# A change to a kernel

A Trainium2 kernel in raw Bass. Each change is traced through the code before it is run; then its result is given, and at the end why.

## The inputs

The reference program's inputs, by name, type and shape:

~~~text
L0_attn_a_x: float32 [4, 1024, 128]
L0_attn_a_Wq: float32 [128, 128]
L0_attn_a_Wk: float32 [128, 128]
L0_attn_a_Wv: float32 [128, 128]
L0_attn_a_Wo: float32 [128, 128]
L0_attn_b_Wq: float32 [128, 128]
L0_attn_b_bq: float32 [128]
L0_attn_b_Wk: float32 [128, 128]
L0_attn_b_bk: float32 [128]
L0_attn_b_Wv: float32 [128, 128]
L0_attn_b_bv: float32 [128]
L0_attn_b_Wa: float32 [16, 128]
L0_attn_b_ba: float32 [16]
L0_attn_b_Wb: float32 [16, 128]
L0_attn_b_bb: float32 [16]
L0_attn_b_conv_q: float32 [128, 1, 4]
L0_attn_b_conv_k: float32 [128, 1, 4]
L0_attn_b_conv_v: float32 [128, 1, 4]
L0_attn_b_Wo: float32 [128, 128]
L0_attn_b_bo: float32 [128]
L0_ffn_gate_w: float32 [128, 8]
L0_ffn_w1: float32 [8, 128, 256]
L0_ffn_w2: float32 [8, 256, 128]
L0_ffn_w3: float32 [8, 128, 256]
~~~

## The kernel

This version passes the check below. Parts that the changes do not touch are left out, as marked.

~~~python
from contextlib import ExitStack
import concourse.bass as bass
from concourse import mybir
F32 = mybir.dt.float32
BF16 = mybir.dt.bfloat16
ALU = mybir.AluOpType
ACT = mybir.ActivationFunctionType
AX = mybir.AxisListType
P = 128
H = 16
D = P // H
B = 4
S = 1024
N = B * S
NT = N // P
TB = S // P
CH = 512
NC_ = N // CH
CT = CH // P
LN_EPS = 1e-5
L2_EPS = 1e-6
NPART = 3
# ... lines 23 to 26 left out
GH = 4
NQ = H // GH
E, F = 8, 256
MF = F // P
VW = D + 1
class Count:
    def __init__(self, eng, sem, start=0):
        self.eng, self.sem, self.n = eng, sem, start
    def done(self, ins):
        ins.then_inc(self.sem, 1)
        self.n = self.n + 1
        self.eng.wait_ge(self.sem, self.n)
def wait_used(eng, sem, value):
    if not (isinstance(value, int) and value <= 0):
        eng.wait_ge(sem, value)
# ... lines 42 to 50 left out
class Mem:
    def __init__(self, nc, ctx, phase):
        self.nc, self.ctx, self.phase, self.used = nc, ctx, phase, []
    def sb(self, name, shape, dt=F32):
        return self.ctx.enter_context(self.nc.sbuf_tensor(f"{self.phase}_{name}", shape, dt))
    def ps(self, name, shape, dt=F32):
        return self.ctx.enter_context(self.nc.psum_tensor(f"{self.phase}_{name}", shape, dt))
    def sem(self, name):
        s = self.ctx.enter_context(self.nc.semaphore(f"{self.phase}_{name}"))
        self.used.append(s)
        return s
    def sems(self, name, n):
        return [self.sem(f"{name}{i}") for i in range(n)]
# ... lines 64 to 78 left out
def load_and_turn_weights(nc, g, ins):
    with ExitStack() as ctx:
# ... lines 81 to 96 left out
        s_chain = m.sem("chain")
# ... lines 98 to 120 left out
        def _(pool):
# ... lines 122 to 127 left out
            pool.affine_select(out=g.ident[:, :], in_=g.ident[:, :], compare_op=ALU.not_equal, fill=1.0,
                               base=0, pattern=[[-1, P]], channel_multiplier=1).then_inc(s_id, 1)
            for d in range(D):
                for i, w in enumerate([D / (D - 1), 1.0 / (D - 1)]):
                    v = g.varsel[:, i, 32 * i:32 * i + H]
                    pool.wait_ge(s_sel, 2 * d + i)
                    pool.affine_select(out=v, in_=v, compare_op=ALU.not_equal, fill=w, base=-H * d,
                                       pattern=[[-1, H]], channel_multiplier=1).then_inc(s_sel, 1)
# ... lines 136 to 160 left out
def bn_stats_of(nc, g, tile):
    if isinstance(tile, int):
        return nc.vector.bn_stats(g.stats[:, tile, :], g.x[:, tile, :])
    one = bass.ds(tile, 1)
    return nc.vector.bn_stats(g.stats[:, one, :].rearrange("p o s -> p (o s)"),
                              g.x[:, one, :].rearrange("p o c -> p (o c)"))
# ... lines 167 to 176 left out
        s_chain = m.sem("chain")
# ... lines 178 to 202 left out
def project_qkv(nc, g, scr):
    with ExitStack() as ctx:
# ... lines 205 to 216 left out
        s_xn = m.sems("xn", 2)
        s_turn = m.sems("turned", 2)
        s_xnT = m.sems("xnT", 2)
        s_proj = [m.sems(f"proj_{w}", 2) for w in "qk"]
        s_v = m.sems("v", 2)
        s_vout = m.sems("v_out", 2)
        s_sq = [m.sems(f"square_{w}", 2) for w in "qk"]
        s_p1 = [m.sems(f"part1_{w}", 2) for w in "qk"]
        s_r = [m.sems(f"rest_{w}", 2) for w in "qk"]
        s_p2 = [m.sems(f"part2_{w}", 2) for w in "qk"]
        s_p3 = [m.sems(f"part3_{w}", 2) for w in "qk"]
        s_var = m.sems("var", 2)
        s_v1 = m.sems("vpart1_", 2)
        s_vr = m.sems("vrest", 2)
        s_v2 = m.sems("vpart2_", 2)
        s_v3 = m.sems("vpart3_", 2)
        s_out = m.sems("stored", 2)
# ... lines 234 to 237 left out
        def _(pool):
            pool.memset(g.v1[:, :, :, D:VW], 1.0).then_inc(s_ones, 1)
            n = 1
            for op in (*g.q_op, *g.k_op):
                pool.wait_ge(s_ones, n)
                pool.memset(op[64:P, :, :].bitcast(mybir.dt.uint32), 0).then_inc(s_ones, 1)
# ... lines 244 to 249 left out
        def _(act):
            def normalise(i, p):
                wait_used(act, s_turn[p], i)
                for t in range(CT):
                    tile = (2 * i + p) * CT + t
                    ins = act.activation(xn[:, p, t, :], g.x[:, bass.ds(tile, 1), :], ACT.Identity,
                                         bias=g.nmr[:, bass.ds(tile, 1)], scale=g.rstd[:, bass.ds(tile, 1)])
                ins.then_inc(s_xn[p], 1)
            normalise(0, 0)
            def body(i, last):
                for p in range(2):
# ... lines 261 to 263 left out
                    for w in range(2):
# ... lines 265 to 267 left out
                        act.activation(parts[w][:, p, 0, :], ps_qk[w][p][:, :], ACT.Copy).then_inc(s_p1[w][p], 1)
                    for w in range(2):
                        act.wait_ge(s_r[w][p], i + 1)
                        act.activation(parts[w][:, p, 1, :], rest[w][:, p, :], ACT.Copy).then_inc(s_p2[w][p], 1)
                    act.wait_ge(s_var[p], i + 1)
                    act.activation(vparts[:, p, 0, :], ps_var[0:48, :], ACT.Copy).then_inc(s_v1[p], 1)
                    act.wait_ge(s_vr[p], i + 1)
                    act.activation(vparts[:, p, 1, :], vrest[:, p, :], ACT.Copy).then_inc(s_v2[p], 1)
            chunk_pairs(act, body)
        @block.tensor
        def _(pe):
            def turn(i, p):
                pe.wait_ge(s_xn[p], i + 1)
# ... lines 281 to 364 left out
def load_terms(sp, g, scr, b, s, i):
    heads, tok, row = slice(s * GH, (s + 1) * GH), slice(b * S, (b + 1) * S), i * NPART * K1
# ... lines 367 to 375 left out
STEPS = GH * TB
STRIP = 32
def attend(nc, g, scr):
    with ExitStack() as ctx:
# ... lines 380 to 466 left out
        def _(pe):
            def scores_for_max(b, s, a, k):
# ... lines 469 to 475 left out
                for c in range(P // STRIP):
                    at = qt * P + c * STRIP
# ... lines 478 to 482 left out
            def scores_for_prob(b, s, j):
                u = NQ * b + s
                half, kt, h = j // STEPS, j % STEPS // GH, j % GH
# ... lines 486 to 489 left out
                for c in range(P // STRIP):
                    at = kt * P + c * STRIP
# ... lines 492 to 494 left out
            def pv(b, s, v, part):
                u = NQ * b + s
                half, kt = v // TB, v % TB
# ... lines 498 to 512 left out
            def combine(b, s, half):
                u = NQ * b + s
                pe.wait_ge(s_acc, 2 * u + half + 1)
# ... lines 516 to 519 left out
            def turn_max(b, s):
# ... lines 521 to 524 left out
                pe.transpose(ps_acc[0][0:STEPS, 0:P], negmax[:, s % 2, :], g.ident[:, :]).then_inc(s_nmT, 1)
# ... lines 526 to 557 left out
        def _(act):
            def copy_acc(b, s, half, part):
                u = NQ * b + s
                if part == 0:
                    act.wait_ge(s_pv, 4 * TB * u + 2 * TB * (half + 1))
                    if not (b == 0 and s == 0):
                        act.wait_ge(s_comb, 2 * u + half - 1)
# ... lines 565 to 568 left out
            def take_max(u):
# ... lines 570 to 572 left out
                act.activation(nm_rows[:, :], ps_acc[0][0:STEPS, 0:P], ACT.Copy).then_inc(s_split, 1)
# ... lines 574 to 592 left out
        def _(dve):
# ... lines 594 to 600 left out
            def normalise(b, s, half):
                u = NQ * b + s
                dve.wait_ge(s_comb, 2 * u + half + 1)
                dve.reciprocal(rsum[:, half, :, :], comb[half][:, :, :, D]).then_inc(s_rsum, 1)
                dve.wait_ge(s_rsum, 2 * u + half + 1)
                tile = b * TB + half * CT
                out = g.o[:, tile:tile + CT, s * GH * D:(s + 1) * GH * D].rearrange("p t (g d) -> p t g d", g=GH)
                dve.tensor_tensor(out, comb[half][:, :, :, 0:D],
                                  rsum[:, half, :, :].unsqueeze(3).to_broadcast([P, CT, GH, D]),
                                  ALU.mult).then_inc(s_norm, 1)
# ... lines 611 to 627 left out
def project_out_a(nc, g, ins):
    with ExitStack() as ctx:
# ... lines 630 to 633 left out
        ps_y = [m.ps(f"ps_y{p}", [P, CH]) for p in range(2)]
# ... lines 635 to 648 left out
        def _(sp):
            for e in range(E):
                sp.dma_start(g.w_all[:, e, 0:F], ins["f_w1"][e]).then_inc(g.s_experts, 16)
                sp.dma_start(g.w_all[:, e, F:2 * F], ins["f_w3"][e]).then_inc(g.s_experts, 16)
                sp.dma_start(g.w_all[:, e, 2 * F:3 * F].rearrange("p (m c) -> p m c", m=MF),
                             ins["f_w2"][e].rearrange("(m p) c -> p m c", p=P)).then_inc(g.s_experts, 16)
        @block.scalar
        def _(act):
            def take_o(c):
                act.wait_ge(s_turn, c + 1)
                wait_used(act, s_y, c - 1)
                act.activation(oT[:, c % 2, :], ps_t[c % 2][:, :], ACT.Copy).then_inc(s_oT, 1)
            def take_x(c):
                act.wait_ge(s_xturn, c + 1)
                wait_used(act, s_log, c - 1)
                act.activation(xT[:, c % 2, :], ps_x[c % 2][:, :], ACT.Copy).then_inc(s_xT, 1)
# ... lines 665 to 713 left out
        def _(dve):
# ... lines 715 to 717 left out
            for c in range(NC_):
                dve.wait_ge(s_y, c + 1)
                xc = g.x[:, c * CT:(c + 1) * CT, :]
                dve.tensor_tensor(xc, xc, ps_y[c % 2][:, :].rearrange("p (t c) -> p t c", t=CT),
                                  ALU.add).then_inc(s_add, 1)
                dve.wait_ge(s_add, c + 1)
                for t in range(CT):
                    bn_stats_of(nc, g, c * CT + t)
            dve.wait_ge(s_log, NC_)
# ... lines 727 to 738 stand in the diff
    _, values = nc.values_load_multi_w_load_instructions(
        where, engines=[engine], min_val=0, max_val=max(NT * ROW, E * WE),
        skip_runtime_bounds_check_because="the plan is made of counts that the shapes bound")
    return values
def bounded(nc, value, low, high):
    return nc.s_assert_within(value, low, high,
                              skip_runtime_bounds_check_because="the plan is made of counts that the shapes bound")
def part_of(tile):
    return max(i for i in range(len(PARTS)) if PARTS[i] <= tile)
def moe(nc, g, ins, scr, phase, layer, norm_next, out=None):
    with ExitStack() as ctx:
        m = Mem(nc, ctx, phase)
        wall = g.w_all[:, :, :].rearrange("p e f -> p (e f)")
        xr = m.sb("xr", [P, NT, ROW])
# ... lines 753 to 758 left out
        earlier = m.sb("earlier", [P, P])
# ... lines 760 to 762 left out
        tile_back = m.sb("tile_back", [P, 1])
        unit = m.sb("unit", [P, NT])
        incid = m.sb("incid", [P, E, PAIRS])
        order = m.sb("order", [P, P])
        exp_f = m.sb("exp_f", [P, E])
        tile_b = m.sb("tile_b", [P, 1], BF16)
        exp_b = m.sb("exp_b", [P, E], BF16)
        left = m.sb("left", [P, NT, E])
        at = m.sb("at", [P, NT, E])
        hot = m.sb("hot", [P, 2, NT, E])
# ... lines 773 to 786 stand in the diff
        weight = m.sb("weight", [P, 2, NT])
        part = m.sb("part", [P, 2, NT, E])
        upper = m.sb("upper", [P, PAIRS])
        lower = m.sb("lower", [P, PAIRS])
        meets = m.sb("meets", [P, PAIRS])
        hits = m.sb("hits", [P, E, PAIRS])
        needed = m.sb("needed", [P, E])
        local = m.sb("local", [P, E])
        prefix = m.sb("prefix", [P, 1])
        upto = m.sb("upto", [P, E])
        turn_of = m.sb("turn_of", [P, E, P], BF16)
        w_f = m.sb("w_f", [1, NPASS])
        c_f = m.sb("c_f", [1, NPASS])
        row_at = m.sb("row_at", [1, NPASS], mybir.dt.int32)
# ... lines 801 to 818 stand in the diff
        s_var = m.sem("var")
        s_std = m.sem("std")
        s_nmr = m.sem("scales")
        s_xn = m.sem("xn")
        s_tables = m.sem("tables")
        s_incid = m.sem("incidence")
        s_earlier = m.sem("earlier")
        s_carry = m.sem("carry")
        s_clear = m.sem("cleared")
        s_chain = m.sem("route_chain")
        s_chosen = m.sem("chosen")
        s_pos = m.sem("positions")
        s_count = m.sem("tile_counts")
        s_prefix = m.sem("tile_prefix")
        s_turns = m.sem("pass_turns")
        s_passes = m.sem("passes")
        s_plan = m.sem("plan")
        s_gap = m.sem("gap")
        s_tanh = m.sem("tanh")
        s_weight = m.sem("weights_in_rows")
        s_ids = m.sem("ids_set")
        s_slot = m.sem("slots")
        s_scat, s_back = g.s_scat, g.s_back
        s_load = m.sems("tiles_loaded", len(PARTS) - 1)
        s_rid = m.sem("row_ids_loaded")
        s_gturn = m.sem("rows_turned")
        s_gT = m.sem("rowsT")
        s_wb = m.sem("weights_copied")
        s_up = m.sem("up")
        s_silu = m.sem("silu")
# ... lines 849 to 880 stand in the diff
            def count_up(t, **kw):
                return pool.iota(t, base=kw.get("base", 0), pattern=kw.get("pattern", [[0, 1]]),
                                 channel_multiplier=kw.get("lanes", 0), allow_small_or_imprecise_dtypes=True)
            count_up(rank[:, :], base=E, pattern=[[-1, E]]).then_inc(s_tables, 1)
            pool.memset(unit[:, :], 1.0).then_inc(s_tables, 1)
            pool.memset(earlier[:, :], 1.0).then_inc(s_earlier, 1)
# ... lines 887 to 894 stand in the diff
            pool.memset(carry[:, :, 0:1], 0.0).then_inc(s_carry, 1)
            count_up(tile_from[:, :], lanes=P).then_inc(s_tables, 1)
            count_up(tile_to[:, :], base=P, lanes=P).then_inc(s_tables, 1)
            pool.memset(incid[:, :, :], 0.0).then_inc(s_incid, 1)
            pool.wait_ge(s_incid, 1)
            for i in range(E - 1):
                pool.memset(incid[:, i, pairs_of(i)], 1.0).then_inc(s_incid, 1)
                for j, e in enumerate(range(E)[partners(i)]):
# ... lines 903 to 947 stand in the diff
                    mm = pe.matmul(ps_up[n % 3][:, i * P:(i + 1) * P], wbuf[:, n % 3, i * P:(i + 1) * P],
# ... lines 949 to 965 stand in the diff
            turn_rows(1)
            for n in range(NPASS):
                up(n, row)
                if n + 1 < NPASS:
# ... lines 970 to 976 stand in the diff
        @block.scalar
        def _(act):
            act.wait_ge(s_eps, 1)
# ... lines 980 to 993 stand in the diff
                return act.value_load(w_at[0:1, n:n + 1], min_val=0, max_val=(E - 1) * WE)
            def silu(n):
                act.wait_ge(s_up, n + 1)
                wait_used(act, s_h, n - 2)
                act.activation(gate[:, n % 3, :], ps_up[n % 3][:, 0:F], ACT.Silu).then_inc(s_silu, 1)
            act.wait_ge(g.s_experts, 16 * 3 * E)
            act.wait_ge(s_plan, 1)
            for n in range(3):
                copy_weights(n, start_of(n))
            for n in range(NPASS):
                if n + 3 < NPASS:
                    at0 = start_of(n + 3)
                silu(n)
                if n + 3 < NPASS:
                    copy_weights(n + 3, at0)
        @block.vector
        def _(dve):
            chain = Count(dve, s_chain)
            def also(op):
                op.then_inc(s_chain, 1)
                chain.n = chain.n + 1
# ... lines 1015 to 1028 left out
            def find_best():
                wide = lambda a: a.unsqueeze(2).to_broadcast([P, NT, E])
                ranks = rank[:, :].unsqueeze(1).to_broadcast([P, NT, E])
                for i, src in enumerate((g.raw[:, :, :], left[:, :, :])):
                    top, idx, is_top = best[:, i, :], index[:, i, :], hot[:, i, :, :]
                    chain.done(dve.tensor_reduce(top, src, AX.X, ALU.max))
                    chain.done(dve.tensor_tensor(at[:, :, :], src, wide(top), ALU.is_equal))
                    if i == 0:
                        dve.wait_ge(s_tables, 1)
                    chain.done(dve.tensor_tensor(at[:, :, :], at[:, :, :], ranks, ALU.mult))
                    chain.done(dve.tensor_reduce(idx, at[:, :, :], AX.X, ALU.max))
                    chain.done(dve.tensor_tensor(is_top, wide(idx), ranks, ALU.is_equal))
                    if i == 0:
                        chain.done(dve.scalar_tensor_tensor(out=left[:, :, :], in0=is_top, scalar=-3e38,
                                                            in1=src, op0=ALU.mult, op1=ALU.add))
                        scales()
                chain.done(dve.tensor_tensor(lead[:, :], best[:, 0, :], best[:, 1, :], ALU.subtract))
                dve.tensor_tensor(gap[:, 0, :], lead[:, :], g.rstd[:, :], ALU.mult)
                dve.scalar_tensor_tensor(out=gap[:, 1, :], in0=lead[:, :], scalar=-1.0, in1=g.rstd[:, :],
                                         op0=ALU.mult, op1=ALU.mult).then_inc(s_gap, 1)
                chain.done(dve.tensor_tensor(both[:, :, :], hot[:, 0, :, :], hot[:, 1, :, :], ALU.add))
# ... lines 1050 to 1060 stand in the diff
                chain.done(dve.tensor_tensor(part[:, :, :, :], hot[:, :, :, :],
                                             weight[:, :, :].unsqueeze(3).to_broadcast([P, 2, NT, E]), ALU.mult))
                dve.tensor_tensor(xr[:, :, COL_W:COL_W + E], part[:, 0, :, :], part[:, 1, :, :],
                                  ALU.add).then_inc(s_weight, 1)
            def pair_totals():
                dve.wait_ge(s_pos, 1)
# ... lines 1067 to 1073 stand in the diff
                chain.done(dve.tensor_scalar(lower[:, :], base[:, :], tile_from[:, 0:1], None, ALU.max))
                chain.done(dve.tensor_tensor(meets[:, :], upper[:, :], lower[:, :], ALU.is_gt))
                dve.wait_ge(s_incid, 1 + E - 1 + PAIRS)
                chain.done(dve.tensor_tensor(hits[:, :, :], incid[:, :, :],
                                             meets[:, :].unsqueeze(1).to_broadcast([P, E, PAIRS]), ALU.mult))
                chain.done(dve.tensor_reduce(needed[:, :], hits[:, :, :], AX.X, ALU.max))
                dve.tensor_tensor_scan(local[:, :], unit[:, 0:E], needed[:, :], 0.0, ALU.mult,
                                       ALU.add).then_inc(s_count, 1)
            def places():
                dve.wait_ge(s_carry, 2)
                chain.done(dve.tensor_tensor_scan(place[:, :, :].rearrange("p k t -> p (k t)"),
# ... lines 1085 to 1091 stand in the diff
                dve.wait_ge(s_prefix, 1)
                chain.done(dve.tensor_copy(prefix[:, :], ps_prefix))
                dve.wait_ge(s_count, 1)
                chain.done(dve.scalar_tensor_tensor(out=upto[:, :], in0=local[:, :], scalar=prefix[:, 0:1],
                                                    in1=needed[:, :], op0=ALU.add, op1=ALU.mult))
                dve.wait_ge(s_tables, 5)
                dve.tensor_tensor(turn_of[:, :, :], order[:, :].unsqueeze(1).to_broadcast([P, E, P]),
# ... lines 1099 to 1105 stand in the diff
                                              in1=ps_exp[:, 0:NPASS], op0=ALU.mult, op1=ALU.add))
                also(dve.tensor_copy(pe_at[:, :, 0], row_at[:, :]))
                also(dve.tensor_copy(dve_at[:, :, 0], row_at[:, :]))
                chain.done(dve.tensor_scalar(w_at[:, :], w_f[:, :], float((COL_ZERO - COL_W) * WE), None, ALU.add))
                also(dve.tensor_copy(pe_at[:, :, 1], w_at[:, :]))
                chain.done(dve.tensor_scalar(dve_at[:, :, 1], c_f[:, :], float(COL_ZERO), None, ALU.add))
                dve.tensor_copy(w_f[:, :], w_at[:, :]).then_inc(s_plan, 1)
            spreads()
            find_best()
# ... lines 1115 to 1124 stand in the diff
                dve.tensor_copy(xgT[:, j * P:(j + 1) * P], ps_g[:, j % 4 * P:(j % 4 + 1) * P]).then_inc(s_gT, 1)
            def product(n):
                dve.wait_ge(s_silu, n + 1)
                wait_used(dve, s_y, n - 2)
                dve.tensor_tensor(hT[:, n % 3, :], gate[:, n % 3, :], ps_up[n % 3][:, F:2 * F],
# ... lines 1130 to 1136 stand in the diff
                dve.scalar_tensor_tensor(out=tile, in0=ps_y[n % 2][:, 0:P], scalar=xs_flat[:, bass.ds(col, 1)],
                                         in1=tile, op0=ALU.mult, op1=ALU.add).then_inc(s_sum, 1)
            dve.wait_ge(s_clear, 1)
            take_rows(0)
# ... lines 1141 to 1156 stand in the diff
K = 4
LEFT = K // 2
def project_conv(nc, g, scr, sumsq):
    with ExitStack() as ctx:
        m = Mem(nc, ctx, "conv")
        HB = S // CH
        UNITS = 3 * HB
# ... lines 1164 to 1170 left out
        ps_x = [m.ps(f"ps_x{i}", [P, CH]) for i in range(HB)]
        ps = [m.ps(f"ps{i}", [P, CH]) for i in range(3)]
        ps_g = [m.ps(f"ps_g{i}", [48, CH]) for i in range(HB)]
        ps_s = m.ps("ps_s", [P, 2, TB])
        s_pad = m.sem("padded")
        s_xn = m.sems("xn", HB)
        s_turn = m.sems("turned", HB)
# ... lines 1178 to 1184 left out
        s_y = m.sems("y", 3)
        s_z = m.sems("z", 3)
        s_sq = m.sems("squared", 2)
        s_sum = m.sem("summed")
        s_ss = m.sem("sums_out")
        s_out = m.sems("stored", 3)
# ... lines 1191 to 1202 left out
        def _(pe):
            def turn(b):
                for i in range(HB):
                    pe.wait_ge(s_xn[i], b + 1)
# ... lines 1207 to 1239 left out
        def _(act):
            def normalise(b):
                for i in range(HB):
                    wait_used(act, s_turn[i], b)
                    for t in range(CT):
                        tile = b * TB + i * CT + t
                        ins = act.activation(xn[:, i, t, :], g.x[:, bass.ds(tile, 1), :], ACT.Identity,
                                             bias=g.nmr[:, bass.ds(tile, 1)], scale=g.rstd[:, bass.ds(tile, 1)])
                    ins.then_inc(s_xn[i], 1)
            def first_silu(b, w):
                wait_used(act, s_y[w], b)
                for i in range(HB):
                    j = HB * w + i
                    act.wait_ge(s_mm, UNITS * b + j + 1)
                    act.activation(u[:, w, LEFT + i * CH:LEFT + (i + 1) * CH], ps[j % 3][:, :],
                                   ACT.Silu, bias=g.bias_qkv[:, w:w + 1]).then_inc(s_got, 1)
            def gates(b):
                wait_used(act, s_about, 32 * b)
                for i in range(HB):
                    act.wait_ge(s_gmm, HB * b + i + 1)
                    act.activation(ab[:, i, :], ps_g[i][:, :], ACT.Identity, bias=g.bias_ab[:, :]).then_inc(s_ab, 1)
            def second_silu(b, w):
                act.wait_ge(s_y[w], b + 1)
                wait_used(act, s_out[w], 16 * b)
                act.activation(z[:, w, :], y[:, w, :], ACT.Silu).then_inc(s_z[w], 1)
# ... lines 1265 to 1286 left out
        def _(dve):
# ... lines 1288 to 1304 left out
            def take_sums(b):
                dve.wait_ge(s_sum, b + 1)
                dve.tensor_copy(sumsq[:, :, bass.ds(b * TB, TB)], ps_s[:, :, :]).then_inc(s_ss, 1)
# ... lines 1308 to 1319 left out
        def _(sp):
# ... lines 1321 to 1325 left out
            def body(b, last):
                store_gates(b)
                for w in range(3):
                    sp.wait_ge(s_z[w], b + 1)
                    sp.dma_start(scr.qkv[w][:, bass.ds(b * S, S)], z[:, w, :]).then_inc(s_out[w], 16)
# ... lines 1331 to 1341 left out
def solve_and_scan(nc, g, scr, sumsq, q_scale, q, k_chan, a_chan):
    with ExitStack() as ctx:
# ... lines 1344 to 1378 left out
        s_chain = m.sem("chain")
# ... lines 1380 to 1382 left out
        s_win = m.sems("window_loaded", 2)
        s_step = m.sems("step", 2)
# ... lines 1385 to 1387 left out
        s_uout = m.sems("u_stored", 2)
        s_chan = m.sem("channels_loaded")
        s_kchan = m.sem("k_channels_loaded")
        HALF = P // 2
# ... lines 1392 to 1396 left out
        lanes = [(th, b, slice(HALF * th + H * b, HALF * th + H * (b + 1))) for th in range(2) for b in range(B)]
        NL = len(lanes)
        @block.sync
        def _(sp):
# ... lines 1401 to 1409 left out
            sp.dma_start(a_chan[:, :], scr.ab[0].unsqueeze(1).to_broadcast([H, D, N])).then_inc(s_chan, 16)
# ... lines 1411 to 1428 left out
            def load_w(w):
                p, src, tok, blocks, both = window(w)
# ... lines 1431 to 1433 left out
            def load_k(w):
                p, src, tok, blocks, both = window(w)
                for dst in both:
                    sp.dma_start(kd[dst, p, :, :], k[src, :, tok]).then_inc(s_win[p], 16)
            def load_v(w):
                p, src, tok, blocks, both = window(w)
# ... lines 1440 to 1468 left out
        def _(pe):
            pe.wait_ge(s_inv, 2)
            pe.transpose(ps_norm[0:NT, :], norm[:, 1, :], g.ident[:, :]).then_inc(s_turn, 1)
# ... lines 1472 to 1579 left out
        def _(act):
# ... lines 1581 to 1600 left out
            for th, b, lane in lanes:
                act.dma_start(k_scale[lane, :], scr.k_scale.rearrange("(b x t) -> x b t", b=B, x=2)[th, b]
                              .unsqueeze(0).to_broadcast([H, TH])).then_inc(s_ks, 16)
# ... lines 1604 to 1612 left out
def delta_out(nc, g, scr, q_scale, q, k, a):
    with ExitStack() as ctx:
# ... lines 1615 to 1627 left out
        ps_y = [m.ps(f"ps_y{i}", [P, CT, P]) for i in range(2)]
        s_in = m.sems("loaded", 4)
# ... lines 1630 to 1635 left out
        s_S = m.sem("S")
# ... lines 1637 to 1653 left out
        def _(pool):
            pool.memset(same[:, :, :], 1.0).then_inc(s_same, 1)
            pool.wait_ge(s_same, 1)
            pool.affine_select(out=same[:, :, :], in_=same[:, :, :], compare_op=ALU.is_ge, fill=0.0, base=0,
                               pattern=[[-D, H], [0, D]], channel_multiplier=1).then_inc(s_same, 1)
            pool.wait_ge(s_same, 2)
            pool.affine_select(out=same[:, :, :], in_=same[:, :, :], compare_op=ALU.is_ge, fill=0.0, base=D - 1,
                               pattern=[[D, H], [0, D]], channel_multiplier=-1).then_inc(s_same, 1)
# ... lines 1662 to 1671 left out
        def _(pe):
            pe.matmul(ps_y[0][:, 0, :], g.ones[0:1, :], g.bo_row[:, :], start=True, stop=True).then_inc(s_bo, 1)
# ... lines 1674 to 1796 left out
def build(nc, ins, out, stop=None):
    g, scr = Shared(), Shared()
    scr.terms = [nc.dram_tensor(f"terms_{w}", (NPART, K1, H, N), BF16, kind="Internal").ap() for w in "qk"]
    scr.qkv = [nc.dram_tensor(f"delta_{w}", (P, N), F32, kind="Internal").ap() for w in "qkv"]
    scr.ab = nc.dram_tensor("delta_ab", (2, H, N), F32, kind="Internal").ap()
    scr.k_scale = nc.dram_tensor("delta_k_scale", (N,), F32, kind="Internal").ap()
    scr.k = nc.dram_tensor("delta_k_normed", (P, N), F32, kind="Internal").ap()
    scr.xg = nc.dram_tensor("expert_rows", (N, ROW), F32, kind="Internal").ap()
    scr.xd = nc.dram_tensor("rows_and_out", (N, P), F32, kind="Internal").ap()
    scr.u = nc.dram_tensor("delta_u", (P, N), F32, kind="Internal").ap()
# ... lines 1807 to 1809 left out
        g.ident = m.sb("ident", [P, P])
# ... lines 1811 to 1820 left out
        g.s_experts = m.sem("experts_loaded")
# ... lines 1822 to 1880 left out
~~~

## The check

Each version is built for the chip and then run in the instruction-level simulator with its race detector on. The run must end, and the outputs must be finite and agree with the reference within bounds. A version can fail by a data race, a semaphore race, a deadlock, NaN or inf, wrong values, a read of memory that it has not written, or a refusal by the build. The simulator fills memory that was never written with NaN and refuses most reads of bytes that still belong to an earlier tile. The race detector takes semaphore waits and drains, with what follows from them, as order. Queue order serves between TensorE's matmuls and transposes, except in the row-tile case below; on another engine it does not order a compute instruction's write after an earlier compute instruction's read, whatever the distance. It also counts as data races, when nothing orders them, two engines on one PSUM bank and 32-partition quadrant, reads included; two matmuls from different row tiles of one tiling mode into one bank and quadrant; and two Pool instructions in which different Q7 cores both read or both write the same 16 partitions, the cores being counted from each operand's start partition. A wait on an engine's compute instruction covers its earlier compute instructions. Most reads of SBUF or PSUM bytes last written under another tensor's name are refused, padding included.

## Change 1, to the kernel above

~~~diff
--- before.py
+++ after.py
@@ -727,12 +727,14 @@
             dve.tensor_copy(g.raw[:, :, :], ps_z[:, 0:NT * E].rearrange("p (t e) -> p t e", e=E))
 PAIRS = E * (E - 1) // 2
 ROW0 = [i * (E - 1) - i * (i - 1) // 2 for i in range(E)]
-NPASS = 2 * NT + PAIRS - 1
+ND = 4
+NS = NT - ND
+NPASS = 2 * NS + PAIRS - 1
 COL_W, COL_ID, COL_ZERO, ROW = P, P + E, P + 12, 144
 PIECE = 4
 NPIECE = NT // PIECE
-PARTS = [0, 1, 2, 4, 8, 16, 24, 32]
-BACK = 8
+PARTS = [0, 1, 2, 4, 8, 16, 22, NS]
+BACK = 7
 WE = 3 * F
 ONES_AT = 8
 def two_loads(nc, where, engine):
@@ -773,14 +775,14 @@
         best = m.sb("best", [P, 2, NT])
         index = m.sb("index", [P, 2, NT])
         both = m.sb("both", [P, NT, E])
-        carry = m.sb("carry", [P, PAIRS, NT + 1])
-        member = m.sb("member", [P, PAIRS, NT + 1])
-        place = m.sb("place", [P, PAIRS, NT + 1])
-        picked = m.sb("picked", [P, PAIRS, NT])
+        carry = m.sb("carry", [P, PAIRS, NS + 1])
+        member = m.sb("member", [P, PAIRS, NS + 1])
+        place = m.sb("place", [P, PAIRS, NS + 1])
+        picked = m.sb("picked", [P, PAIRS, NS])
         chosen = m.sb("chosen", [P, PAIRS])
         ends = m.sb("ends", [P, PAIRS])
         base = m.sb("base", [P, PAIRS])
-        slot_f = m.sb("slot_f", [P, NT])
+        slot_f = m.sb("slot_f", [P, NS])
         lead = m.sb("lead", [P, NT])
         gap = m.sb("gap", [P, 2, NT])
         tanh = m.sb("tanh", [P, 2, NT])
@@ -801,18 +803,22 @@
         w_at = m.sb("w_at", [1, NPASS], mybir.dt.int32)
         pe_at = m.sb("pe_at", [1, NPASS, 2], mybir.dt.int32)
         dve_at = m.sb("dve_at", [1, NPASS, 2], mybir.dt.int32)
-        slot = m.sb("slot", [P, NT], mybir.dt.uint32)
-        ids = m.sb("ids", [P, NT, 2], mybir.dt.uint32)
-        xs = m.sb("xs", [P, NT, ROW])
+        slot = m.sb("slot", [P, NS], mybir.dt.uint32)
+        ids = m.sb("ids", [P, NS, 2], mybir.dt.uint32)
+        xs = m.sb("xs", [P, NS, ROW])
         xs_flat = xs[:, :, :].rearrange("p t o -> p (t o)")
-        xgT = m.sb("xgT", [P, NT * P])
+        xgT = m.sb("xgT", [P, NS * P])
         wbuf = m.sb("wbuf", [P, 3, 2 * F])
         gate = m.sb("gate", [P, 3, F])
         hT = m.sb("hT", [P, 3, MF * P])
-        y = m.sb("y", [P, NT * P])
+        y = m.sb("y", [P, NS * P])
+        xdT = m.sb("xdT", [P, CH])
+        gate_d = m.sb("gate_d", [P, 2, CH])
+        hT_d = m.sb("hT_d", [P, 2, MF, CH])
+        y_d = m.sb("y_d", [P, ND, P])
         ps_p = m.ps("ps_p", [P, CH])
         ps_g = m.ps("ps_g", [P, CH])
-        ps_up = [m.ps(f"ps_up{i}", [P, 2 * F]) for i in range(3)]
+        ps_up = [m.ps(f"ps_up{i}", [P, 2 * F]) for i in range(4)]
         ps_y = [m.ps(f"ps_y{i}", [P, CH]) for i in range(2)]
         s_kept = m.sem("x_kept")
         s_eps = m.sem("eps")
@@ -849,32 +855,47 @@
         s_h = m.sem("h")
         s_y = m.sem("y")
         s_sum = m.sem("y_summed")
-        s_home = m.sems("x_back", NT // BACK)
+        s_home = m.sems("x_back", NS // BACK)
+        s_dturn = m.sem("first_tiles_turned")
+        s_dT = m.sem("first_tilesT")
+        s_dup = m.sem("first_up")
+        s_dsilu = m.sem("first_silu")
+        s_dh = m.sem("first_h")
+        s_dy = m.sem("first_y")
+        s_dsum = m.sem("first_summed")
+        s_dadd = m.sem("first_added")
+        s_dout = m.sem("first_stored")
         block = m.block()
         before, total = ps_p[:, 0:PAIRS], ps_p[:, PAIRS:2 * PAIRS]
         ps_prefix = ps_p[:, 2 * PAIRS:2 * PAIRS + 1]
         ps_row, ps_exp = ps_p[0:1, P:2 * P], ps_p[0:1, 2 * P:3 * P]
         resid = scr.xd if out is None else out.rearrange("b s c -> (b s) c")
-        resid_tiles = resid.rearrange("(t p) c -> p t c", p=P)
-        landed = 16 * NT * (layer + 1)
+        resid_tiles = resid.rearrange("(p t) c -> p t c" if out is None else "(t p) c -> p t c", p=P)
+        per_tile, per_lane = (1, NT) if out is None else (P, 1)
+        landed = 16 * NS * (layer + 1)
         def partners(i):
             return slice(i + 1, E) if i % 2 == 0 else slice(E - 1, i, -1)
         def pairs_of(i):
             return slice(ROW0[i], ROW0[i] + E - 1 - i)
         @block.sync
         def _(sp):
-            sp.dma_start(resid_tiles, g.x[:, :, :]).then_inc(s_kept, 16)
+            sp.dma_start(resid_tiles[:, ND:, :], g.x[:, ND:, :]).then_inc(s_kept, 16)
             sp.wait_ge(s_scat, landed)
             for i, (at, end) in enumerate(zip(PARTS, PARTS[1:])):
                 sp.dma_start(xs[:, at:end, :], scr.xg[at * P:end * P, :].rearrange("(t p) o -> p t o", p=P)
                              ).then_inc(s_load[i], 16)
                 if i == 4:
-                    sp.dma_start(ids[:, :, :], scr.xg.bitcast(mybir.dt.uint32)[:, COL_ID:COL_ID + 2].rearrange(
+                    sp.dma_start(ids[:, :, :], scr.xg.bitcast(mybir.dt.uint32)[0:NS * P, COL_ID:COL_ID + 2].rearrange(
                         "(t p) o -> p t o", p=P)).then_inc(s_rid, 16)
+            if not norm_next:
+                sp.wait_ge(s_dadd, 1)
+                sp.dma_start(resid_tiles[:, 0:ND, :], g.x[:, 0:ND, :]).then_inc(s_dout, 16)
             sp.wait_ge(s_back, landed)
+            if not norm_next:
+                sp.wait_ge(s_dout, 16)
             if norm_next:
-                for i in range(NT // BACK):
-                    some = slice(i * BACK, (i + 1) * BACK)
+                for i in range(NS // BACK):
+                    some = slice(ND + i * BACK, ND + (i + 1) * BACK)
                     sp.dma_start(g.x[:, some, :], resid_tiles[:, some, :]).then_inc(s_home[i], 16)
         @block.gpsimd
         def _(pool):
@@ -887,8 +908,8 @@
             pool.wait_ge(s_earlier, 1)
             pool.affine_select(out=earlier[:, :], in_=earlier[:, :], compare_op=ALU.is_gt, fill=0.0,
                                base=0, pattern=[[1, P]], channel_multiplier=-1).then_inc(s_earlier, 1)
-            pool.iota(xr[:, :, COL_ID:COL_ID + 1].bitcast(mybir.dt.int32), pattern=[[P, NT], [0, 1]], base=0,
-                      channel_multiplier=1).then_inc(s_ids, 1)
+            pool.iota(xr[:, :, COL_ID:COL_ID + 1].bitcast(mybir.dt.int32), pattern=[[per_tile, NT], [0, 1]],
+                      base=0, channel_multiplier=per_lane).then_inc(s_ids, 1)
             pool.memset(xr[:, :, COL_ID + 1:ROW], 0.0).then_inc(s_ids, 1)
             pool.memset(carry[:, :, :], 1.0).then_inc(s_carry, 1)
             pool.wait_ge(s_carry, 1)
@@ -903,45 +924,77 @@
                     pool.memset(incid[:, e, ROW0[i] + j:ROW0[i] + j + 1], 1.0).then_inc(s_incid, 1)
             count_up(order[:, :], base=1, pattern=[[1, P]]).then_inc(s_tables, 1)
             count_up(exp_f[:, :], base=COL_W - COL_ZERO, pattern=[[1, E]]).then_inc(s_tables, 1)
-            count_up(tile_back[:, :], base=-(NT - 1) * P, lanes=P).then_inc(s_tables, 1)
+            count_up(tile_back[:, :], base=-(NS - 1) * P, lanes=P).then_inc(s_tables, 1)
             pool.wait_ge(s_tables, 7)
             pool.tensor_copy(tile_b[:, :], tile_back[:, :]).then_inc(s_tables, 1)
             pool.tensor_copy(exp_b[:, :], exp_f[:, :]).then_inc(s_tables, 1)
             pool.memset(y[:, :], 0.0).then_inc(s_clear, 1)
             pool.wait_ge(s_ids, 2)
-            pool.wait_ge(s_xn, NPIECE)
             pool.wait_ge(s_weight, 1)
             pool.wait_ge(s_slot, 1)
-            for t in range(NT):
-                pool.indirect_dma_start(scr.xg, bass.IndirectOffsetOnAxis(slot[:, t:t + 1], 0), xr[:, t, :],
+            for t in range(NS):
+                pool.wait_ge(s_xn, (ND + t) // PIECE + 1)
+                pool.indirect_dma_start(scr.xg, bass.IndirectOffsetOnAxis(slot[:, t:t + 1], 0), xr[:, ND + t, :],
                                         None).then_inc(s_scat, 16)
             pool.wait_ge(s_kept, 16)
             pool.wait_ge(s_rid, 16)
-            for t in range(NT):
+            for t in range(NS):
                 pool.wait_ge(s_sum, min(2 * t + PAIRS + 1, NPASS))
                 pool.indirect_dma_start(resid, bass.IndirectOffsetOnAxis(ids[:, t, 0:1], 0), y[:, t * P:(t + 1) * P],
                                         None, compute_op=ALU.add).then_inc(s_back, 16)
         @block.tensor
         def _(pe):
+            def first_up(u):
+                e, i = u // MF, u % MF
+                wait_used(pe, s_dh, u - 1)
+                for half in range(2):
+                    at0 = e * WE + half * F + i * P
+                    mm = pe.matmul(ps_up[(2 * u + half) % 4][:, :], wall[:, at0:at0 + P], xdT[:, :],
+                                   start=True, stop=True)
+                mm.then_inc(s_dup, 1)
+            def first_down(e):
+                pe.wait_ge(s_dh, MF * (e + 1))
+                wait_used(pe, s_dsum, e - 1)
+                for t in range(ND):
+                    for i in range(MF):
+                        at0 = e * WE + 2 * F + i * P
+                        mm = pe.matmul(ps_y[e % 2][:, t * P:(t + 1) * P], hT_d[:, e % 2, i, t * P:(t + 1) * P],
+                                       wall[:, at0:at0 + P], start=(i == 0), stop=(i == MF - 1))
+                mm.then_inc(s_dy, 1)
+            pe.wait_ge(s_xn, 1)
+            for t in range(ND):
+                mm = pe.transpose(ps_g[:, t * P:(t + 1) * P], xr[:, t, 0:P], g.ident[:, :])
+            mm.then_inc(s_dturn, 1)
+            pe.wait_ge(g.s_experts, 16 * 3 * E)
+            pe.wait_ge(s_dT, 1)
+            first_up(0)
+            first_up(1)
             pe.wait_ge(s_earlier, 2)
             pe.wait_ge(s_chosen, 1)
             pe.matmul(before, earlier[:, :], chosen[:, :], start=True, stop=True)
             pe.matmul(total, g.ones[:, :], chosen[:, :], start=True, stop=True).then_inc(s_pos, 1)
-            pe.wait_ge(s_count, 1)
-            pe.matmul(ps_prefix, earlier[:, :], local[:, E - 1:E], start=True, stop=True).then_inc(s_prefix, 1)
-            pe.wait_ge(s_turns, 1)
-            pe.wait_ge(s_tables, 9)
-            for e in range(E):
-                pe.matmul(ps_row, tile_b[:, :], turn_of[:, e, :], start=(e == 0), stop=(e == E - 1))
-            for e in range(E):
-                mm = pe.matmul(ps_exp, exp_b[:, e:e + 1], turn_of[:, e, :], start=(e == 0), stop=(e == E - 1))
-            mm.then_inc(s_passes, 1)
+            for e in range(1, E):
+                first_up(2 * e)
+                first_up(2 * e + 1)
+                first_down(e - 1)
+                if e == 1:
+                    pe.wait_ge(s_count, 1)
+                    pe.matmul(ps_prefix, earlier[:, :], local[:, E - 1:E], start=True, stop=True).then_inc(s_prefix, 1)
+                if e == 2:
+                    pe.wait_ge(s_turns, 1)
+                    pe.wait_ge(s_tables, 9)
+                    for j in range(E):
+                        pe.matmul(ps_row, tile_b[:, :], turn_of[:, j, :], start=(j == 0), stop=(j == E - 1))
+                    for j in range(E):
+                        mm = pe.matmul(ps_exp, exp_b[:, j:j + 1], turn_of[:, j, :], start=(j == 0), stop=(j == E - 1))
+                    mm.then_inc(s_passes, 1)
+            first_down(E - 1)
             def turn_rows(j):
                 pe.wait_ge(s_load[part_of(j)], 16)
                 wait_used(pe, s_gT, j)
                 pe.transpose(ps_g[:, j % 4 * P:(j % 4 + 1) * P], xs[:, j, 0:P], g.ident[:, :]).then_inc(s_gturn, 1)
             def up(n, row):
-                pe.wait_ge(s_gT, min(n // 2 + 1, NT))
+                pe.wait_ge(s_gT, min(n // 2 + 1, NS))
                 pe.wait_ge(s_wb, n + 1)
                 wait_used(pe, s_h, n - 2)
                 for i in range(2 * MF):
@@ -949,17 +1002,18 @@
                                    xgT[:, bass.ds(row, P)], start=True, stop=True)
                 mm.then_inc(s_up, 1)
             def down(n, at0):
+                if n == 0:
+                    pe.wait_ge(s_dsum, E)
                 pe.wait_ge(s_h, n + 1)
                 wait_used(pe, s_sum, n - 1)
                 for i in range(MF):
                     mm = pe.matmul(ps_y[n % 2][:, 0:P], hT[:, n % 3, i * P:(i + 1) * P],
                                    wall[:, bass.ds(at0 + (2 * F + i * P), P)], start=(i == 0), stop=(i == MF - 1))
                 mm.then_inc(s_y, 1)
-            pe.wait_ge(g.s_experts, 16 * 3 * E)
             pe.wait_ge(s_plan, 1)
             def addresses(n):
                 at = two_loads(nc, pe_at[0:1, n, :], nc.tensor.engine)
-                return bounded(nc, at[0], 0, (NT - 1) * P), bounded(nc, at[1], 0, (E - 1) * WE)
+                return bounded(nc, at[0], 0, (NS - 1) * P), bounded(nc, at[1], 0, (E - 1) * WE)
             row, start = addresses(0)
             starts = {0: start}
             turn_rows(0)
@@ -970,7 +1024,7 @@
                     row, starts[n + 1] = addresses(n + 1)
                 if n >= 2:
                     down(n - 2, starts.pop(n - 2))
-                if n % 2 == 0 and n // 2 + 2 < NT:
+                if n % 2 == 0 and n // 2 + 2 < NS:
                     turn_rows(n // 2 + 2)
             for n in (NPASS - 2, NPASS - 1):
                 down(n, starts.pop(n))
@@ -980,14 +1034,30 @@
             act.wait_ge(s_var, 1)
             act.activation(std[:, :], var[:, :], ACT.Sqrt, bias=eps[:, :], scale=1.0 / P).then_inc(s_std, 1)
             act.wait_ge(s_nmr, 1)
-            for q in range(NPIECE):
+            def normalise(q):
                 for tile in range(q * PIECE, (q + 1) * PIECE):
                     op = act.activation(xr[:, tile, 0:P], g.x[:, tile, :], ACT.Identity,
                                         bias=g.nmr[:, tile:tile + 1], scale=g.rstd[:, tile:tile + 1])
                 op.then_inc(s_xn, 1)
-                if q == 2:
-                    act.wait_ge(s_gap, 1)
-                    act.activation(tanh[:, :, :], gap[:, :, :], ACT.Tanh, scale=0.5).then_inc(s_tanh, 1)
+            def first_silu(e):
+                for u in (2 * e, 2 * e + 1):
+                    act.wait_ge(s_dup, u + 1)
+                    wait_used(act, s_dh, u - 1)
+                    act.activation(gate_d[:, u % 2, :], ps_up[2 * u % 4][:, :], ACT.Silu).then_inc(s_dsilu, 1)
+            normalise(0)
+            normalise(1)
+            act.wait_ge(s_dturn, 1)
+            act.activation(xdT[:, :], ps_g[:, :], ACT.Copy).then_inc(s_dT, 1)
+            normalise(2)
+            act.wait_ge(s_gap, 1)
+            act.activation(tanh[:, :, :], gap[:, :, :], ACT.Tanh, scale=0.5).then_inc(s_tanh, 1)
+            first_silu(0)
+            normalise(3)
+            normalise(4)
+            for e in range(1, E):
+                first_silu(e)
+                if 4 + e < NPIECE:
+                    normalise(4 + e)
             def copy_weights(n, at0):
                 act.activation(wbuf[:, n % 3, :], wall[:, bass.ds(at0, 2 * F)], ACT.Copy).then_inc(s_wb, 1)
             def start_of(n):
@@ -1050,11 +1120,11 @@
             def count_pairs():
                 for i in range(E - 1):
                     n = E - 1 - i
-                    also(dve.tensor_tensor(member[:, pairs_of(i), 1:NT + 1],
-                                           both[:, :, i:i + 1].rearrange("p t o -> p o t").to_broadcast([P, n, NT]),
-                                           both[:, :, partners(i)].rearrange("p t e -> p e t"), ALU.mult))
+                    also(dve.tensor_tensor(member[:, pairs_of(i), 1:NS + 1],
+                                           both[:, ND:, i:i + 1].rearrange("p t o -> p o t").to_broadcast([P, n, NS]),
+                                           both[:, ND:, partners(i)].rearrange("p t e -> p e t"), ALU.mult))
                 dve.wait_ge(s_chain, chain.n)
-                dve.tensor_reduce(chosen[:, :], member[:, :, 1:NT + 1], AX.X, ALU.add).then_inc(s_chosen, 1)
+                dve.tensor_reduce(chosen[:, :], member[:, :, 1:NS + 1], AX.X, ALU.add).then_inc(s_chosen, 1)
             def weigh():
                 dve.wait_ge(s_tanh, 1)
                 chain.done(dve.tensor_scalar(weight[:, :, :], tanh[:, :, :], 0.5, 0.5, ALU.mult, ALU.add))
@@ -1067,7 +1137,7 @@
                 dve.wait_ge(s_tables, 2)
                 chain.done(dve.tensor_tensor_scan(ends[:, :], unit[:, 0:PAIRS], total, 0.0, ALU.mult, ALU.add))
                 chain.done(dve.tensor_tensor(base[:, :], ends[:, :], total, ALU.subtract))
-                also(dve.tensor_tensor(member[:, :, 0:1], base[:, :].unsqueeze(2), before.unsqueeze(2), ALU.add))
+                chain.done(dve.tensor_tensor(member[:, :, 0:1], base[:, :].unsqueeze(2), before.unsqueeze(2), ALU.add))
             def experts_of_tiles():
                 dve.wait_ge(s_tables, 4)
                 also(dve.tensor_scalar(upper[:, :], ends[:, :], tile_to[:, 0:1], None, ALU.min))
@@ -1085,7 +1155,7 @@
                                                   carry[:, :, :].rearrange("p k t -> p (k t)"),
                                                   member[:, :, :].rearrange("p k t -> p (k t)"), 0.0,
                                                   ALU.mult, ALU.add))
-                chain.done(dve.tensor_tensor(picked[:, :, :], member[:, :, 1:NT + 1], place[:, :, 1:NT + 1], ALU.mult))
+                chain.done(dve.tensor_tensor(picked[:, :, :], member[:, :, 1:NS + 1], place[:, :, 1:NS + 1], ALU.mult))
                 chain.done(dve.tensor_reduce(slot_f[:, :], picked[:, :, :].rearrange("p k t -> p t k"), AX.X, ALU.add))
                 dve.tensor_scalar(slot[:, :], slot_f[:, :], -1.0, None, ALU.add).then_inc(s_slot, 1)
             def order_passes():
@@ -1099,7 +1169,7 @@
                                   upto[:, :].unsqueeze(2).to_broadcast([P, E, P]), ALU.is_equal).then_inc(s_turns, 1)
             def read_plan():
                 dve.wait_ge(s_passes, 1)
-                also(dve.tensor_scalar(row_at[:, :], ps_row[:, 0:NPASS], float((NT - 1) * P), None, ALU.add))
+                also(dve.tensor_scalar(row_at[:, :], ps_row[:, 0:NPASS], float((NS - 1) * P), None, ALU.add))
                 chain.done(dve.tensor_scalar(w_f[:, :], ps_exp[:, 0:NPASS], float(E - 1 - (COL_ZERO - COL_W)), float(WE),
                                              ALU.min, ALU.mult))
                 also(dve.scalar_tensor_tensor(out=c_f[:, :], in0=row_at[:, :], scalar=ROW / P,
@@ -1115,10 +1185,44 @@
             count_pairs()
             weigh()
             pair_totals()
+            places()
+            def first_product(u):
+                dve.wait_ge(s_dsilu, u + 1)
+                wait_used(dve, s_dy, u // MF - 1)
+                dve.tensor_tensor(hT_d[:, u // MF % 2, u % MF, :], gate_d[:, u % 2, :],
+                                  ps_up[(2 * u + 1) % 4][:, :], ALU.mult).then_inc(s_dh, 1)
+            def first_sum(e):
+                dve.wait_ge(s_dy, e + 1)
+                wait_used(dve, s_dsum, e)
+                for t in range(ND):
+                    weight = xr[:, t, COL_W + e:COL_W + e + 1]
+                    part_y = ps_y[e % 2][:, t * P:(t + 1) * P]
+                    if e == 0:
+                        op = dve.tensor_scalar(y_d[:, t, :], part_y, weight, None, ALU.mult)
+                    else:
+                        op = dve.scalar_tensor_tensor(out=y_d[:, t, :], in0=part_y, scalar=weight, in1=y_d[:, t, :],
+                                                      op0=ALU.mult, op1=ALU.add)
+                op.then_inc(s_dsum, 1)
+            first_product(0)
+            first_product(1)
             experts_of_tiles()
-            places()
-            order_passes()
-            read_plan()
+            dve.wait_ge(s_weight, 1)
+            for e in range(1, E):
+                first_product(2 * e)
+                first_product(2 * e + 1)
+                first_sum(e - 1)
+                if e == 1:
+                    order_passes()
+                if e == 3:
+                    read_plan()
+            first_sum(E - 1)
+            dve.wait_ge(s_dsum, E)
+            dve.wait_ge(s_xn, 1)
+            dve.tensor_tensor(g.x[:, 0:ND, :], g.x[:, 0:ND, :], y_d[:, :, :], ALU.add).then_inc(s_dadd, 1)
+            if norm_next:
+                dve.wait_ge(s_dadd, 1)
+                for t in range(ND):
+                    bn_stats_of(nc, g, t)
             dve.wait_ge(s_plan, 1)
             def take_rows(j):
                 dve.wait_ge(s_gturn, j + 1)
@@ -1130,7 +1234,7 @@
                                   ALU.mult).then_inc(s_h, 1)
             def add(n):
                 at = two_loads(nc, dve_at[0:1, n, :], nc.vector.engine)
-                row, col = bounded(nc, at[0], 0, (NT - 1) * P), bounded(nc, at[1], COL_W, (NT - 1) * ROW + COL_ZERO)
+                row, col = bounded(nc, at[0], 0, (NS - 1) * P), bounded(nc, at[1], COL_W, (NS - 1) * ROW + COL_ZERO)
                 dve.wait_ge(s_y, n + 1)
                 wait_used(dve, s_sum, n)
                 tile = y[:, bass.ds(row, P)]
@@ -1141,16 +1245,16 @@
             take_rows(1)
             for n in range(NPASS):
                 product(n)
-                if n % 2 == 0 and n // 2 + 2 < NT:
+                if n % 2 == 0 and n // 2 + 2 < NS:
                     take_rows(n // 2 + 2)
                 if n >= 2:
                     add(n - 2)
             for n in (NPASS - 2, NPASS - 1):
                 add(n)
             if norm_next:
-                for i in range(NT // BACK):
+                for i in range(NS // BACK):
                     dve.wait_ge(s_home[i], 16)
-                    for t in range(i * BACK, (i + 1) * BACK):
+                    for t in range(ND + i * BACK, ND + (i + 1) * BACK):
                         bn_stats_of(nc, g, t)
 def moe_layer(nc, g, ins, scr, phase, layer, norm_next, out=None):
     moe(nc, g, ins, scr, phase + "_moe", layer, norm_next, out)
~~~

### Trace

1. The diff, in order.
   - Constants: ND=4, NS=28, NPASS=2·28+28−1=83, PARTS ends 16, 22, 28, BACK=7.
   - `carry`, `member`, `place`, `picked`, `slot_f`, `slot`, `ids`, `xs`, `xgT`, `y` shrink to NS. New: `xdT`, `gate_d`, `hT_d`, `y_d`, a fourth `ps_up` bank, nine semaphores.
   - `resid_tiles` is `(p t)` when `out is None`. `landed` becomes 16·NS·(layer+1).
   - SP keeps and reloads only tiles 4 to 31, and in the last layer stores tiles 0 to 3 itself.
   - Pool: new ids, scatters of tiles ND+t, `s_xn` waited per tile.
   - PE: dense experts for tiles 0 to 3, interleaved with the planning matmuls.
   - ACT: `normalise` split, `first_silu` added.
   - DVE: counting over ND:, `places` moved earlier, `first_product` and `first_sum`, an add into `g.x`, statistics of tiles 0 to 3.

2. Space. PSUM: `ps_p`, `ps_g`, four `ps_up`, two `ps_y`, each one 2 KiB bank, make 8 of 8. Does a global PSUM tensor exist? `project_conv` already takes 2+3+2+1=8 banks, so none can be open there. SBUF grows by 2048+4096+8192+2048=16384 bytes. It shrinks by 2304+2048+2048 for `xs`, `xgT`, `y` and 4·448 for the pair buffers, so net growth is near 8 KiB. The large printed buffers (`g.x`, `w_all`, `xr`, `xs`, `xgT`, `y`, the pair arrays and the new ones), with `g.o` if global, come to about 165 KiB against the roughly 208 KiB that the Trainium skill's page on SBUF gives as usable. Some allocations are left out, so the exact total cannot be formed.

3. Ids and rows. With `out is None`, row p·32+t holds tile t, lane p, and the iota gives t·1+p·32: equal. With `out`, the row is t·128+p and the iota gives the same. The scatter pairs `slot[:, t:t + 1]` with `xr[:, ND + t, :]`, and `member` column t+1 comes from `both[:, ND:...]` index t. Slots cover 0 to 3583 once each, and `xs` and `ids` read exactly rows 0 to 3583. All of `scr.xg` that is read has been written. NS//BACK=4 reloads cover 4 to 31. `part_of(27)` is 6, and `s_load` has 7 semaphores.

4. Plan arithmetic. `tile_back` holds −3456+128p, at most 12800=100·128, exact in bf16. `row_at` adds 27·128 back. An unused pass has row 3456, `ps_exp`=0, min(0, 7−12)=−5, expert 7 and column COL_ZERO, whose weight is zero. `s_sum` waits: t=0 asks 29, t=27 asks min(83, 83). 83 passes fit in the 128 orders.

5. Does `places` before `experts_of_tiles` read an unfinished `member[:, :, 0:1]`? That write changed from `also` to `chain.done`, so it is waited for. `s_carry` 2 is Pool's and depends on nothing here. The reads of `before` and `total` precede the op that raises `s_count`, and PE writes `ps_prefix` in the same bank only after `pe.wait_ge(s_count, 1)`. `ps_row` and `ps_exp` come after `s_turns`, hence after DVE's copy of `ps_prefix`.

6. Start of the dense path. ACT `normalise(0)` raises `s_xn` to 1; PE transposes four tiles into `ps_g` and raises `s_dturn`; ACT copies to `xdT` and raises `s_dT`. PE waits for `s_dT` before anything else, so the later `turn_rows(0)` cannot meet ACT's read of that bank. `first_up(0)` writes banks 0 and 1, `first_up(1)` banks 2 and 3. Then PE waits for `s_chosen`, which DVE reaches without PE. `weigh` needs tanh, which needs `s_gap` and `s_dturn` only. No cycle.

7. Dense buffers. `first_up(2)` waits `s_dh`≥1. Product 0 has then read bank 1, and it waited for silu 0, which read bank 0. Silu u waits `s_dh`≥u−1, so `gate_d` slot u%2 is free. `hT_d` slot e%2 is reused with `s_dy`≥e−1, that is down(e−2) done. `ps_y[e%2]` is rewritten after `s_dsum`≥e−1. In `y_d`, sum e waits `s_dsum`≥e. Each t group finishes both i matmuls before the next begins, so the start flag, which by the Trainium skill's page on PSUM clears the whole bank's bits, interrupts no open group.

8. Is there a cycle in the interleaving?
   - e=1: PE does ups 2, 3 (`s_dh` 1, 2), down 0 (`s_dh` 2), then `s_count`. DVE has done products 0 and 1 and `experts_of_tiles` before product 2, so it arrives. DVE does products 2, 3, sum 0, `order_passes` (`s_prefix`, raised after down 0).
   - e=2: PE does ups 4, 5, down 1, then `s_turns`, raised at DVE's e=1. It closes.
   - e=3: DVE does products 6, 7, sum 2, `read_plan`; `s_passes` is raised at PE's e=2, and ups 6 and 7 follow it.
   - e=7: ups 14, 15 need `s_dh` 13, 14; down 6; then down 7 needs `s_dh` 16 and `s_dsum` 6. DVE passes sum 7 with `s_dy` 8.
   - ACT runs normalise 5, 6, 7 after e=1, 2, 3. `s_xn` reaches 8, and Pool's last wait is 31//4+1=8.

9. Values of the dense path. Stationary `wall` at e·768+half·256+i·128 is w1 or w3, giving [f, token]. Silu is taken on half 0 and multiplied by half 1. Down uses `hT_d` as stationary with w2 at 512+i·128, giving [token, c]. The weight is `xr[:, t, COL_W + e]`, zero for unchosen experts, read after `s_weight`. Tensor operands start in partition 0, and each DVE op takes at most one PSUM input.

10. Hand-over to the sparse loop. `up(0)` writes bank 0. PE waited `s_dh`≥16 in `first_down(7)`, which covers every dense reader of `ps_up`. `down(0)` waits `s_dsum`≥8, so both `ps_y` banks have been read. `ps_up[3]` is no longer used.

11. `g.x[:, 0:ND]` is written by DVE after `s_xn`≥1 (ACT has read it) and the keeping DMA no longer touches it. The in-place add needs `y_d` complete: `dve.wait_ge(s_dsum, E)`. The statistics follow `s_dadd`. The reload writes only tiles 4 onward, after `s_back`, which implies `s_kept`.

12. Last layer: SP's store of tiles 0 to 3 into `out` is unordered with Pool's accumulating scatters. Do bytes overlap? Scattered ids are t·128+p with t≥4, so rows start at 512, while the store covers rows 0 to 511. The Trainium skill's page on DMA warns about accumulates on the same bytes only, and these differ. A detector that took an indirect target as the whole tensor would object, but the earlier scatters to `scr.xg`, which carry no waits between them and passed, speak against it. SP waits `s_dadd` only after issuing all loads, so nothing is held up, and `s_dout` is waited.

13. `landed`: 28 scatters of 16 per layer, 448 then 896, the same for `s_back`. Only full totals are waited for.

14. Weighing. No fault was found in counts, banks, layout or order. The riskiest new access is the unordered store of tiles 0 to 3 beside the accumulating scatters, closed by `xr[:, ND + t, :]`, which limits the ids to rows from 512 up. After that comes the reuse of `ps_up` and `ps_y`, closed by `s_dh` 16 and `pe.wait_ge(s_dsum, E)`. The forecast is that the version passes, with residual doubt about space and how indirect writes are judged.

Verdict before the run: it passes the check (chance of passing: 77 in 100).

### Result

The version passed the check. It also gave the right result on a Trainium2 chip.

## Why change 1 passed

A near version failed with a data race:

~~~text
RaceCondition: Single-core race (core 0)
READ(moe1_moe_member) without proper synchronization with prior op WRITE(moe1_moe_member) which is DVE instruction #790, but this READ is only synchronized with DVE instructions through #789.
Prior Instruction I-22593 : DVE TensorTensor wait:S[moe1_moe_route_chain]>=29 out=[dt.float32@moe1_moe_member_set:[[812, 128], [29, 28]]] in=[dt.float32@moe1_moe_base_set:[[28, 128], [1, 28]], dt.float32@moe1_moe_ps_p_set:[[512, 128], [1, 28]]] op=AluOpType.add  update:S[moe1_moe_route_chain]++1
[cut]
~~~

From that version to this one:

~~~diff
--- before.py
+++ after.py
@@ -1138,5 +1138,5 @@
                 chain.done(dve.tensor_tensor_scan(ends[:, :], unit[:, 0:PAIRS], total, 0.0, ALU.mult, ALU.add))
                 chain.done(dve.tensor_tensor(base[:, :], ends[:, :], total, ALU.subtract))
-                also(dve.tensor_tensor(member[:, :, 0:1], base[:, :].unsqueeze(2), before.unsqueeze(2), ALU.add))
+                chain.done(dve.tensor_tensor(member[:, :, 0:1], base[:, :].unsqueeze(2), before.unsqueeze(2), ALU.add))
             def experts_of_tiles():
                 dve.wait_ge(s_tables, 4)
~~~

The place most easily broken is column 0 of `member`. `places()` now runs straight after `pair_totals()`, and its `tensor_tensor_scan` reads all of `member`. Between the column 0 write and that scan stands only `dve.wait_ge(s_carry, 2)`, which concerns Pool's work. The order therefore rests on `chain.done(dve.tensor_tensor(member[:, :, 0:1], ...))`, which increments `s_chain` and waits for the new count.

The near version used `also`, which increments and does not wait. Its message names the write: DVE #790, a TensorTensor add of `base` and `ps_p` into `member`, 28 elements at step 29 in a row of 812 = 28·29. The read of `member` was synchronized only through #789. That read is the scan in `places()`.

In the original kernel `also` was enough, because `experts_of_tiles()` ran in between and its `chain.done` calls waited for counts that include this write.

The rule comes from the message and the check: program order on Vector does not order a read after a write. The Trainium skill's Vector page agrees: the DRAIN does not make a same-engine read-after-write safe. The near version on a chip: not run. This version passed there too.

The trace in hindsight. The forecast was right. Step 5 decided it: "changed from `also` to `chain.done`, so it is waited for". Two statements are false.

Step 2, "come to about 165 KiB": the buffers it lists, with `g.o` and all in fp32, make 149840 bytes, about 146 KiB.

Step 6, tanh "needs `s_gap` and `s_dturn` only": ACT also waits first on `s_eps`, `s_var` and `s_nmr`; still no cycle.

Step 2's total rested on left-out allocations, and step 12 guessed at how the detector judges an indirect target. The pass settles that the space fits and that the store beside the scatters is accepted. Step 14 ranked that store as riskiest and left out `member`.

To carry over. When a change moves a Vector stage forward, check each write marked by an increment alone that the moved stage reads: the wait that covered it may sit in the stage that used to run between.
